# Reordered products in the very last expert step, with its own ScalarE and VectorE tails, and a fused relu-times-weight in the gate logits

A Trainium2 kernel in raw Bass, reviewed for correctness before it was run.

## The reference

~~~python
import numpy as np
import jax
import jax.numpy as jnp
def _softmax(x, axis=-1):
    return jax.nn.softmax(x, axis=axis)
def _gelu(x):
    return jax.nn.gelu(x, approximate=True)
def _silu(x):
    return jax.nn.silu(x)
def _sigmoid(x):
    return jax.nn.sigmoid(x)
def _layernorm(x, axis=-1, eps=1e-05):
    m = jnp.mean(x, axis=axis, keepdims=True)
    v = jnp.var(x, axis=axis, keepdims=True)
    return (x - m) / jnp.sqrt(v + eps)
def _scatter_add(tgt, idx, src, axis=0):
    return tgt.at[idx].add(src)
def _segment_sum(src, seg, n):
    return jax.ops.segment_sum(src, seg, n)
kernel_name = 'mk_cond_resid_d1_seqx_r2_c23976'
def setup_inputs(seed: int=0):
    np.random.seed(seed)
    _w = jnp.asarray
    def _rec_inputs():
        import jax
        import jax.numpy as jnp
        _rk = jax.random.key(seed)
        x = -0.0003929 + 0.9999 * jax.random.normal(jax.random.fold_in(_rk, 1), (8, 512, 512), jnp.float32)
        _lenS = 512 - jax.random.randint(jax.random.fold_in(_rk, 7), (8,), 0, max(1, 512 // 4) + 1, jnp.int32)
        _lenS2 = 512 - jax.random.randint(jax.random.fold_in(_rk, 8), (8,), 0, max(1, 512 // 4) + 1, jnp.int32)
        itok_B_0_2 = jax.random.randint(jax.random.fold_in(_rk, 11), (8,), 0, 3, jnp.int32)
        return (x, itok_B_0_2)
    x, itok_B_0_2 = _rec_inputs()
    def _L0_cond_setup():
        import jax, jax.numpy as jnp
        import numpy as np
        D_MODEL = 512
        D_FF = 2048
        N_EXPERTS = 5
        BATCH = 8
        SEQ = 1024
        def _gated_ffn(x, wi0, wi1, wo):
            g = jax.nn.gelu(x @ wi0, approximate=True)
            l = x @ wi1
            return g * l @ wo
        key = jax.random.key(seed)
        ks = jax.random.split(key, 12)
        s = 0.02
        inp = {'hidden_states': jax.random.normal(ks[0], (BATCH, SEQ, D_MODEL), jnp.float32), 'type_label': jax.random.randint(ks[1], (BATCH,), 0, N_EXPERTS, jnp.int32), 'Wi0': jax.random.normal(ks[2], (N_EXPERTS, D_MODEL, D_FF), jnp.float32) * s, 'Wi1': jax.random.normal(ks[3], (N_EXPERTS, D_MODEL, D_FF), jnp.float32) * s, 'Wo': jax.random.normal(ks[4], (N_EXPERTS, D_FF, D_MODEL), jnp.float32) * s, 'sWi0': jax.random.normal(ks[5], (D_MODEL, D_FF), jnp.float32) * s, 'sWi1': jax.random.normal(ks[6], (D_MODEL, D_FF), jnp.float32) * s, 'sWo': jax.random.normal(ks[7], (D_FF, D_MODEL), jnp.float32) * s, 'g0': jax.random.normal(ks[8], (2 * D_MODEL, D_MODEL), jnp.float32) * s, 'g1': jax.random.normal(ks[9], (D_MODEL, 2), jnp.float32) * s}
        return inp
    _L0_cond_all = _L0_cond_setup()
    _L0_cond_in = {k: v for k, v in _L0_cond_all.items() if k in ('Wi0', 'Wi1', 'Wo', 'sWi0', 'sWi1', 'sWo', 'g0', 'g1')}
    del _L0_cond_all
    return {'x': x, 'itok_B_0_2': itok_B_0_2, 'L0_cond_Wi0': _L0_cond_in['Wi0'], 'L0_cond_Wi1': _L0_cond_in['Wi1'], 'L0_cond_Wo': _L0_cond_in['Wo'], 'L0_cond_sWi0': _L0_cond_in['sWi0'], 'L0_cond_sWi1': _L0_cond_in['sWi1'], 'L0_cond_sWo': _L0_cond_in['sWo'], 'L0_cond_g0': _L0_cond_in['g0'], 'L0_cond_g1': _L0_cond_in['g1']}
def reference(x, itok_B_0_2, L0_cond_Wi0, L0_cond_Wi1, L0_cond_Wo, L0_cond_sWi0, L0_cond_sWi1, L0_cond_sWo, L0_cond_g0, L0_cond_g1):
    import jax
    import jax.numpy as jnp
    def _L0_cond_ref(hidden_states, type_label, Wi0, Wi1, Wo, sWi0, sWi1, sWo, g0, g1):
        import jax, jax.numpy as jnp
        import numpy as np
        D_MODEL = 512
        D_FF = 2048
        N_EXPERTS = 5
        BATCH = 8
        SEQ = 1024
        def _gated_ffn(x, wi0, wi1, wo):
            g = jax.nn.gelu(x @ wi0, approximate=True)
            l = x @ wi1
            return g * l @ wo
        share_out = _gated_ffn(hidden_states, sWi0, sWi1, sWo)
        wi0 = Wi0[type_label]
        wi1 = Wi1[type_label]
        wo = Wo[type_label]
        hg = jax.nn.gelu(jnp.einsum('bsd,bdf->bsf', hidden_states, wi0), approximate=True)
        hl = jnp.einsum('bsd,bdf->bsf', hidden_states, wi1)
        expert_out = jnp.einsum('bsf,bfd->bsd', hg * hl, wo)
        gate_in = jnp.concatenate([expert_out[:, 0], share_out[:, 0]], axis=-1)
        weights = jax.nn.softmax(jax.nn.relu(gate_in @ g0) @ g1, axis=-1)
        w0 = weights[:, 0][:, None, None]
        w1 = weights[:, 1][:, None, None]
        return expert_out * w0 + share_out * w1
    x = x + _L0_cond_ref(x, itok_B_0_2, L0_cond_Wi0, L0_cond_Wi1, L0_cond_Wo, L0_cond_sWi0, L0_cond_sWi1, L0_cond_sWo, L0_cond_g0, L0_cond_g1)
    return x
_drawn_inputs = setup_inputs
def setup_inputs(seed=0):
    import zlib
    import numpy as np
    out = dict(_drawn_inputs(seed))
    spreads = {}
    factors = {'L0_cond_g0': 8.0, 'L0_cond_g1': 8.0}
    for name, (base, spread) in spreads.items():
        noise = np.random.default_rng([zlib.crc32(name.encode()), seed]).standard_normal(out[name].shape)
        drawn = base * np.exp(spread * noise) if base else spread * noise
        out[name] = jnp.asarray(drawn.astype(out[name].dtype))
    for name, factor in factors.items():
        out[name] = (out[name] * factor).astype(out[name].dtype)
    return out
~~~

## The kernel before

This version passed the check below.

Parts that the change does not touch are left out, as marked.

~~~python
from contextlib import ExitStack
import concourse.bass as bass
from concourse import mybir
F32 = mybir.dt.float32
F32R = mybir.dt.float32r
I32 = mybir.dt.int32
ALU = mybir.AluOpType
ACT = mybir.ActivationFunctionType
AX = mybir.AxisListType
RADD = bass.bass_isa.ReduceOp.add
P = 128
HALF = 256
IDLE_MATMULS = 20
HI, LO = 0, 1
EXPERT, SHARED = 0, 1
GATE, LIN = 0, 1
P5, P1, P6, P2, P7, P3, P4 = range(7)
PRODUCTS = 7
GROUPS = [(0, 4), (4, 6), (6, 7)]
LAST_OF = (P2, P3, P4)
PASSES = [(LO, HI), (HI, LO), (HI, HI)]
STEPS = 8
PAIR_STEPS = 3 * STEPS
PAIR_TURNS = 4 * STEPS
# ... lines 25 to 55 left out
def build(nc, x_cols, x_rows, labels, experts, shared, g0_rows, g1_rows, out):
    BATCH, _, KC, TOK = x_cols.shape
    N_EXPERTS, CHUNKS, _, CHUNK_W = experts.shape
    D = KC * P
    MC = TOK // P
    WI = 2 * D
    NC = g0_rows.shape[1]
    PAIRS = BATCH // 2
    N_STEPS = PAIRS * PAIR_STEPS
    N_TURNS = PAIRS * PAIR_TURNS
    PAIR_ADDS = 2 * STEPS * MC
    assert CHUNK_W == WI + D and KC == 4 and MC == 4 and TOK == 2 * HALF and CHUNKS == 2 * STEPS and BATCH % 2 == 0
    with ExitStack() as ctx:
        def sb(name, shape, dt=F32):
            return ctx.enter_context(nc.sbuf_tensor(name, shape, dt))
        def sem(name):
            return ctx.enter_context(nc.semaphore(name))
# ... lines 73 to 78 left out
        act = sb("act", [P, 2, 2, TOK])
        lin = sb("lin", [P, 2, 2, HALF])
        p5 = sb("p5", [P, 2, HALF])
        hs = [sb(f"hid{p}", [P, 2, 2, TOK], F32R) for p in "hl"]
        s_out = sb("s_out", [P, 2, MC, D])
        g0_sb = sb("g0_sb", [P, NC, D])
        g1_sb = sb("g1_sb", [P, 2, NC])
        gate_row = sb("gate_row", [P, 2, D])
        gate_sum = sb("gate_sum", [P, 2, NC])
        gate_act = sb("gate_act", [P, NC])
        logit_prod = sb("logit_prod", [P, 2, NC])
        logit_part = sb("logit_part", [P, 2])
        logits = sb("logits", [P, 2])
        minus_max = sb("minus_max", [P, 1])
        exp_warm = sb("exp_warm", [P, 1])
        gate_exp = sb("gate_exp", [P, 2])
        gate_den = sb("gate_den", [P, 1])
        gate_inv = sb("gate_inv", [P, 1])
        gate_w = sb("gate_w", [P, 2])
# ... lines 98 to 103 left out
        LAST_ROWS = [(0, PRODUCTS - MC), (PRODUCTS - MC, MC)]
        last_hs = [t[:, 0:2, :, :, :].rearrange("p f a k t -> p f (a k t)") for t in a_op]
        e_out = x_src[:, 0:MC, :, :].rearrange("p m k t -> p m (k t)")
        def bank(name):
            return ctx.enter_context(nc.psum_tensor(name, [P, 512], F32))
        ps_pv = ctx.enter_context(nc.psum_tensor("ps_pv", [P, 2, 512], F32))
# ... lines 110 to 112 left out
        ps_outs = ctx.enter_context(nc.psum_tensor("ps_outs", [P, MC, 512], F32))
        ps_out = [ps_outs[:, m, :] for m in range(MC)]
        def halves(ps):
            return ps.rearrange("p (a t) -> p a t", a=2)
        w_loaded = [sem(f"w_loaded{s}") for s in range(2)]
# ... lines 118 to 144 left out
        gelu_done = sem("gelu_done")
        product_done = sem("product_done")
        hid_hi_done = sem("hid_hi_done")
        hid_ready = sem("hid_ready")
        down_done = sem("down_done")
        added = sem("added")
        out_copied = sem("out_copied")
        row_spread = sem("row_spread")
        gate_prod_done = sem("gate_prod_done")
        gate_act_done = sem("gate_act_done")
        logits_part_done = sem("logits_part_done")
        logits_done = sem("logits_done")
        max_done = sem("max_done")
        exp_done = sem("exp_done")
        weight_step = sem("weight_step")
        mixed = sem("mixed")
        last_down_done = sem("last_down_done")
        last_mixed = sem("last_mixed")
        negative_copied = sem("negative_copied")
        rows_added = sem("rows_added")
        block = ctx.enter_context(nc.Block())
        def schedule(expert_pass, shared_pass):
            for pair in range(PAIRS):
                n0 = pair * PAIR_STEPS
                expert_pass(2 * pair, n0)
                shared_pass(2 * pair, n0 + STEPS)
                expert_pass(2 * pair + 1, n0 + 2 * STEPS)
        A_PLACE = {(0, 0): P1, (0, 1): P2, (1, 0): P7, (1, 1): P4}
        B_PLACE = {(0, 0): P1, (0, 1): P7, (1, 0): P2, (1, 1): P3}
        @block.sync
        def _(sp):
# ... lines 176 to 199 left out
            def load_last_rows():
                sp.wait_ge(x_ready, x_splits(BATCH - 1, 2))
                for to, (m0, m1) in zip(last_rows, LAST_ROWS):
                    sp.dma_start(to, x_rows[BATCH - 1][:, m0:m1, :]).then_inc(last_rows_loaded, 16)
            def store(b):
                sp.dma_start(out[bass.ds(b, 1)].rearrange("b p m d -> (b p) m d"), s_out[:, b % 2, :, :]
# ... lines 206 to 242 left out
            def expert_pass(b, n0):
# ... lines 244 to 248 left out
                for c in range(STEPS):
                    next_a(n0 + c)
                    if c == 1 and b > 0:
                        sp.wait_ge(gate_prod_done, (b - 1) * 2 * NC + NC)
                        load_gate(EXPERT)
                    if c == 2 and b > 0:
                        sp.wait_ge(gate_prod_done, b * 2 * NC)
                        load_rows(b - 1)
                    if c == 4 and b > 0:
                        sp.wait_ge(mixed, b * 2 - 1)
                        load_gate(SHARED)
                    if c == 3 and b == 0:
                        sp.dma_start(g1_sb[:, :, :], g1_rows).then_inc(gate_weights_loaded, 16)
                        load_gate(SHARED)
                    if c == 5:
# ... lines 264 to 271 left out
                    if c == 6 and last:
                        sp.wait_ge(gate_prod_done, b * 2 * NC + NC)
                        load_gate(EXPERT)
                        load_last_rows()
# ... lines 276 to 279 left out
                    next_a(n0 + c)
                    next_wo(n0 + c)
            schedule(expert_pass, shared_pass)
            for m in range(MC):
                sp.wait_ge(last_mixed, m + 1)
                sp.dma_start(out[BATCH - 1, :, m, :], s_out[:, 1, m, :]).then_inc(out_stored, 16)
            sp.wait_ge(out_stored, 16 * (BATCH - 1 + MC))
        @block.tensor
        def _(pe):
            def columns(a, i, j, h, ps, start):
                for k in range(2):
                    for q, (ap, xp) in enumerate(PASSES):
                        mm = nc.tensor.matmul(ps[:, a * HALF:(a + 1) * HALF], a_op[ap][:, i, a, k, :],
                                              x_op[xp][:, j, k, h, :],
                                              start=(start and a == 0 and k == 0 and q == 0),
                                              stop=(a == 1 and k == 1 and q == 2), skip_group_check=True)
                return mm
            def product(i, j, h, ps, start):
                columns(GATE, i, j, h, ps, start)
                return columns(LIN, i, j, h, ps, start)
            def wide_product(i, a, ps, start):
                for k in range(2):
                    for q, (ap, xp) in enumerate(PASSES):
                        mm = nc.tensor.matmul(ps, a_op[ap][:, i, a, k, :],
                                              x_op[xp][:, i, k, :, :].rearrange("p h t -> p (h t)"),
                                              start=(start and k == 0 and q == 0), stop=(k == 1 and q == 2),
                                              skip_group_check=True)
                return mm
            def down(m, s, start, stop, hidden):
# ... lines 309 to 314 left out
            hidden_of = [[t[:, h, :, :] for t in hs] for h in range(2)]
            def direct(i, j, ps, start, order, columns=(GATE, LIN)):
                for q, (ap, xp, ready) in enumerate(order):
                    for done, count in ready:
# ... lines 319 to 356 left out
            def shared_tile(m, h, b, n):
# ... lines 358 to 360 left out
                else:
                    pe.wait_ge(added, b // 2 * PAIR_ADDS + row * MC - MC + (m + 1))
                down(m, n % 2, True, True, hidden_of[h]).then_inc(down_done, 1)
            def expert_step(n, c, b):
                t = first_turn(n)
                h = b % 2
                def operands(i):
                    if i in (P1, P7, P4):
                        pe.wait_ge(a_ready, 6 if n == 1 and i == P1 else a_splits(n, (P1, P7, P4).index(i)))
                    if n == 1 and i == P6:
                        pe.wait_ge(a_ready, a_splits(1, 0))
                    if n > 1 and c == 0 and i == P1:
                        pe.wait_ge(x_ready, x_splits(b, 2))
                    if n == 1 and i in (P5, P6, P7, P4):
                        pe.wait_ge(x_ready, {P5: 5, P6: 6, P7: 7, P4: 8}[i])
                operands(P1)
                c11_taken(t - 1)
                product(P1, P1, h, ps_c11, True).then_inc(p_done[P1], 1)
                operands(P5)
                if n > 1:
                    pe.wait_ge(c12_done, t - 1)
                product(P5, P5, h, ps_p5, True).then_inc(p_done[P5], 1)
                operands(P6)
                pe.wait_ge(p1_copied, t)
                product(P6, P6, h, ps_v, False).then_inc(p_done[P6], 1)
                product(P2, P2, h, ps_c11, False).then_inc(p_done[P2], 1)
                operands(P7)
                pe.wait_ge(v_copied, t)
                product(P7, P7, h, ps_v, False).then_inc(p_done[P7], 1)
                if n == N_STEPS - 1:
                    return
                product(P3, P3, h, ps_p5, False).then_inc(p_done[P3], 1)
                pe.wait_ge(hid_ready, n)
                pe.wait_ge(wo_ready, n)
                if c == 0 and h == 1:
                    for hb in range(2):
                        for m in range(MC):
                            shared_tile(m, hb, b - 1, n - 1)
                else:
                    if n == 1:
                        pe.wait_ge(product_done, 2)
                    of = b - 1 if c == 0 else b
                    for m in range(MC):
                        expert_tile(m, of, n - 1)
                operands(P4)
                pe.wait_ge(u_copied, t)
                product(P4, P4, h, ps_c21, False).then_inc(p_done[P4], 1)
            def shared_turn(n, c, b, a):
                t = first_turn(n) + a
# ... lines 410 to 413 left out
                c11_taken(t - 1)
                wide_product(P1, a, ps_c11[:, :], True).then_inc(p_done[P1], 1)
                pe.wait_ge(c12_done, t - 1)
                wide_product(P5, a, ps_p5, True).then_inc(p_done[P5], 1)
                pe.wait_ge(p1_copied, t)
                wide_product(P6, a, ps_v, False).then_inc(p_done[P6], 1)
                wide_product(P2, a, ps_c11[:, :], False).then_inc(p_done[P2], 1)
                if a == GATE:
                    pe.wait_ge(a_ready, a_splits(n, 1))
                pe.wait_ge(v_copied, t)
                wide_product(P7, a, ps_v, False).then_inc(p_done[P7], 1)
                wide_product(P3, a, ps_p5, False).then_inc(p_done[P3], 1)
                if a == (GATE if c > 0 else LIN):
                    pe.wait_ge(hid_ready, n)
                    pe.wait_ge(wo_ready, n)
                for m in range(MC):
# ... lines 430 to 433 left out
                if a == GATE:
                    pe.wait_ge(a_ready, a_splits(n, 2))
                pe.wait_ge(u_copied, t)
                wide_product(P4, a, ps_c21[:, :], False).then_inc(p_done[P4], 1)
            def expert_pass(b, n0):
                for c in range(1 if b == 0 else 0, STEPS):
                    expert_step(n0 + c, c, b)
            def shared_pass(b, n0):
                for c in range(STEPS):
                    shared_turn(n0 + c, c, b, GATE)
                    shared_turn(n0 + c, c, b, LIN)
            pe.wait_ge(idle_ready, 1)
            for i in range(IDLE_MATMULS):
                nc.tensor.matmul(ps_v, idle[:, 0:P], idle[:, :], start=True, stop=True)
            first_step()
            schedule(expert_pass, shared_pass)
            n, t, b = N_STEPS - 1, N_TURNS - 1, BATCH - 1
            columns(GATE, P3, P3, 1, ps_p5, False)
            pe.wait_ge(a_ready, a_splits(n, 2))
            pe.wait_ge(u_copied, t)
            product(P4, P4, 1, ps_c21, False).then_inc(p_done[P4], 1)
            columns(LIN, P3, P3, 1, ps_p5, False).then_inc(p_done[P3], 1)
            pe.wait_ge(hid_ready, n)
            pe.wait_ge(wo_ready, N_STEPS)
            expert_tile(0, b, n - 1)
            pe.wait_ge(hid_ready, N_STEPS)
            down(0, 1, False, True, last_hs).then_inc(last_down_done, 1)
            expert_tile(1, b, n - 1)
            pe.wait_ge(hid_ready, N_STEPS + 1)
            down(1, 1, False, True, last_hs).then_inc(last_down_done, 1)
            for m in range(2, MC):
                expert_tile(m, b, n - 1)
            pe.wait_ge(hid_ready, N_STEPS + 2)
            for m in range(2, MC):
                down(m, 1, False, True, last_hs).then_inc(last_down_done, 1)
        @block.scalar
        def _(sc):
            def a_hi(m, g):
                if m == 1:
                    sc.wait_ge(direct_done, 4)
                else:
                    sc.wait_ge(p_done[LAST_OF[g]], last_turn(m - 1))
                sc.wait_ge(sums_done, m * 3 - (1 if g == 0 else 0))
                i, j = GROUPS[g]
                nc.scalar.copy(a_op[HI][:, i:j, :, :, :], a_src[m % 2][:, i:j, :, :, :]).then_inc(a_hi_done, 1)
            def x_hi(b, g, t):
                if t > 0:
                    sc.wait_ge(p_done[P4], t)
                sc.wait_ge(x_sums_done, b * 4 + (3 if g == 0 else 4))
                i, j = GROUPS[g]
                nc.scalar.copy(x_op[HI][:, i:j, :, b % 2, :], x_src[:, i:j, :, :]).then_inc(x_hi_done, 1)
            def first_a_hi(i):
                sc.wait_ge(first_a[i], 16)
                nc.scalar.copy(a_op[HI][:, i, :, :, :], a_src[0][:, i, :, :, :]).then_inc(a_hi_done, 1)
            def second_a_hi(i):
                sc.wait_ge(direct_done, 2)
                sc.wait_ge(sums_done, i // 2 + 1)
                nc.scalar.copy(a_op[HI][:, i:i + 2, :, :, :], a_src[1][:, i:i + 2, :, :, :]).then_inc(a_hi_done, 1)
            def first_x_hi(i):
                if i in first_b:
                    sc.wait_ge(first_b[i], 16)
                nc.scalar.copy(x_op[HI][:, i, :, 0, :], x_src[:, i, :, :]).then_inc(x_hi_done, 1)
            def wo_hi(n):
                sc.wait_ge(wo_loaded, n * 32 + 32)
                if n > 1:
                    sc.wait_ge(down_done, downs(down_turn(n - 2)))
                nc.scalar.copy(wo[n % 2][HI][:, :, :], raw_wo[:, :, :]).then_inc(wo_hi_done, 1)
            def hid_hi(n):
                sc.wait_ge(product_done, products(last_turn(n) + 1))
                if n > 0:
                    sc.wait_ge(down_done, downs(down_turn(n - 1)))
                if is_wide(n):
                    nc.scalar.copy(hs[HI][:, :, :, :], act[:, :, :, :]).then_inc(hid_hi_done, 1)
                else:
                    nc.scalar.copy(hs[HI][:, 0, :, :], act[:, LIN, :, :]).then_inc(hid_hi_done, 1)
            def last_hid_hi(t0, t1):
                sc.wait_ge(product_done, products(N_TURNS) - (1 if t1 <= HALF else 0))
                sc.wait_ge(p_done[P5], N_TURNS - 1)
                nc.scalar.copy(last_hs[HI][:, :, t0:t1], act[:, LIN, :, t0:t1]).then_inc(hid_hi_done, 1)
            def gelu(to, of):
                nc.scalar.activation(to, of, ACT.Gelu_apprx_tanh).then_inc(gelu_done, 1)
            def c21_gelu(t):
                if is_lin(t):
                    return
                if t > 0:
                    sc.wait_ge(p_done[P4], t)
                if is_gate(t):
                    gelu(act[:, :, 1, 0:HALF], halves(ps_c21[:, :]))
                else:
                    gelu(act[:, GATE, 1, 0:HALF], ps_c21[:, 0:HALF])
            def c21_taken(t):
                if is_gate(t):
                    sc.wait_ge(gelu_done, gelus(t) + 3)
                else:
                    sc.wait_ge(product_done, products(t) + 3)
            def copy_out(m, b, t):
                sc.wait_ge(down_done, downs(t) - MC + (m + 1))
                nc.scalar.copy(e_out[:, m, :], ps_out[m]).then_inc(out_copied, 1)
            def negative(m):
                sc.wait_ge(added, PAIRS * PAIR_ADDS - MC + (m + 1))
                nc.scalar.activation(ps_out[m], s_out[:, 1, m, :], ACT.Copy, scale=-1.0).then_inc(negative_copied, 1)
            def copies_out(b, t):
                sc.wait_ge(x_ready, x_splits(b + 1, 2))
                for m in range(MC):
                    copy_out(m, b, t)
            def first_step():
                sc.wait_ge(idle_ready, 1)
                nc.scalar.activation(exp_warm[:, :], idle[:, 0:1], ACT.Gelu_apprx_tanh)
                for i in (P1, P2):
                    first_x_hi(i)
                for a in (GATE, LIN):
                    sc.wait_ge(first_a11[a], 16)
                    nc.scalar.copy(a_op[HI][:, P1, a, :, :], a_src[0][:, P1, a, :, :]).then_inc(a_hi_done, 1)
                first_a_hi(P2)
                for i in (P7, P3):
# ... lines 549 to 561 left out
            def copy_p1(t):
                sc.wait_ge(p_done[P1], t)
                if t > 1:
                    sc.wait_ge(c22_done, t - 1)
                    sc.wait_ge(c12_done, t - 1)
                nc.scalar.copy(ps_v, ps_c11[:, :]).then_inc(p1_copied, 1)
            def save_p5(t):
                sc.wait_ge(p_done[P5], t)
                nc.scalar.copy(p5[:, :, :], halves(ps_p5)).then_inc(p5_saved, 1)
            def copy_v(t):
                sc.wait_ge(p_done[P6], t)
                sc.wait_ge(p5_saved, t)
                nc.scalar.copy(ps_p5, ps_v).then_inc(v_copied, 1)
            def copy_u(t):
                sc.wait_ge(p_done[P7], t)
                c21_taken(t - 1)
                nc.scalar.copy(ps_c21[:, :], ps_v).then_inc(u_copied, 1)
            def expert_step(n, c, b):
                t = first_turn(n)
                very_last = n == N_STEPS - 1
                new_x = b < BATCH - 1
                t0 = t - c - 1
                c21_gelu(t - 1)
                copy_p1(t)
                if n == 1:
                    a_hi(1, 1)
                    sc.wait_ge(x_sums_done, 4)
                    nc.scalar.copy(x_op[HI][:, P7, :, 0, :], x_src[:, P7, :, :]).then_inc(x_hi_done, 1)
                    save_p5(t)
                else:
                    hid_hi(n - 1)
                    save_p5(t)
                copy_v(t)
                if n == 1:
                    hid_hi(0)
                if b == BATCH - 1 and c == 1:
                    for m in range(MC):
                        negative(m)
                a_hi(n, 2)
                if n == 1:
                    first_x_hi(P4)
                if new_x and c == STEPS - 1:
                    x_hi(b + 1, 1, t0)
                    x_hi(b + 1, 2, t0)
                sc.wait_ge(p_done[P2], t)
                if is_wide(n - 1):
                    sc.wait_ge(hid_ready, n)
                gelu(act[:, GATE, 0, 0:HALF], ps_c11[:, 0:HALF])
                copy_u(t)
                if not very_last:
                    a_hi(n + 1, 0)
                else:
                    wo_hi(n)
                    c21_gelu(t)
                    last_hid_hi(0, P)
                    last_hid_hi(P, HALF)
                sc.wait_ge(c22_done, t)
                sc.wait_ge(c12_done, t)
                gelu(act[:, GATE, :, HALF:TOK], act[:, GATE, :, HALF:TOK])
                if new_x and c == STEPS - 2:
                    x_hi(b + 1, 0, t0)
                if not very_last:
                    a_hi(n + 1, 1)
                    wo_hi(n)
                if b > 0 and c == 3:
                    exponentials(b - 1)
                if b > 0 and b % 2 == 0 and c == 0:
                    copies_out(b - 1, t)
            def shared_gate(n, c, b):
                t = first_turn(n)
                c21_gelu(t - 1)
                copy_p1(t)
                hid_hi(n - 1)
                save_p5(t)
                copy_v(t)
                a_hi(n, 2)
                sc.wait_ge(p_done[P2], t)
                sc.wait_ge(hid_ready, n)
                gelu(act[:, :, 0, 0:HALF], halves(ps_c11[:, :]))
                copy_u(t)
                sc.wait_ge(c22_done, t)
                sc.wait_ge(c12_done, t)
                gelu(act[:, :, :, HALF:TOK], act[:, :, :, HALF:TOK])
                wo_hi(n)
# ... lines 646 to 673 left out
        def _(dve):
# ... lines 675 to 711 left out
            def difference(i, one, other):
                nc.vector.tensor_tensor(x_src[:, i, :, :], x_src[:, one, :, :], x_src[:, other, :, :], ALU.subtract
                                        ).then_inc(x_sums_done, 1)
            def wo_lo(n):
                dve.wait_ge(wo_hi_done, n + 1)
                lo(wo[n % 2][LO][:, :, :], raw_wo[:, :, :], wo[n % 2][HI][:, :, :], wo_ready)
            def hid_lo(n):
                dve.wait_ge(hid_hi_done, n + 1)
                if is_wide(n):
                    lo(hs[LO][:, :, :, :], act[:, :, :, :], hs[HI][:, :, :, :], hid_ready)
                else:
                    lo(hs[LO][:, 0, :, :], act[:, LIN, :, :], hs[HI][:, 0, :, :], hid_ready)
            def last_hid_lo(t0, t1, count):
                dve.wait_ge(hid_hi_done, count)
                lo(last_hs[LO][:, :, t0:t1], act[:, LIN, :, t0:t1], last_hs[HI][:, :, t0:t1], hid_ready)
            def c11_product(t):
                if is_lin(t):
                    dve.wait_ge(gelu_done, gelus(t - 1) + 1)
                    dve.wait_ge(p_done[P2], t)
                    nc.vector.tensor_tensor(act[:, :, 0, 0:HALF], act[:, :, 0, 0:HALF], halves(ps_c11[:, :]), ALU.mult
                                            ).then_inc(product_done, 1)
                else:
                    dve.wait_ge(gelu_done, gelus(t) + 1)
                    nc.vector.tensor_tensor(act[:, LIN, 0, 0:HALF], act[:, GATE, 0, 0:HALF], ps_c11[:, HALF:2 * HALF],
                                            ALU.mult).then_inc(product_done, 1)
            def c21_product(t):
                if is_gate(t):
                    return
                if is_lin(t):
                    dve.wait_ge(gelu_done, gelus(t))
                    dve.wait_ge(p_done[P4], t)
                    nc.vector.tensor_tensor(act[:, :, 1, 0:HALF], act[:, :, 1, 0:HALF], halves(ps_c21[:, :]), ALU.mult
                                            ).then_inc(product_done, 1)
                else:
                    dve.wait_ge(gelu_done, gelus(t) + 3)
                    nc.vector.tensor_tensor(act[:, LIN, 1, 0:HALF], act[:, GATE, 1, 0:HALF], ps_c21[:, HALF:2 * HALF],
                                            ALU.mult).then_inc(product_done, 1)
            def last_c21_product():
                t = N_TURNS - 1
                dve.wait_ge(gelu_done, gelus(t) + 2)
                nc.vector.tensor_tensor(act[:, LIN, 1, 0:HALF], act[:, GATE, 1, 0:HALF], ps_c21[:, HALF:2 * HALF], ALU.mult
                                        ).then_inc(product_done, 1)
            def rows_and_shared():
                dve.wait_ge(last_rows_loaded, 32)
                dve.wait_ge(added, PAIRS * PAIR_ADDS)
                for rows, (m0, m1) in zip(last_rows, LAST_ROWS):
                    nc.vector.tensor_tensor(rows, rows, s_out[:, 1, m0:m1, :], ALU.add).then_inc(rows_added, 1)
            def last_row():
                dve.wait_ge(last_down_done, 1)
                nc.vector.tensor_tensor(e_out[0:1, 0, :], ps_outs[0:1, 0, :], s_out[0:1, 1, 0, :], ALU.add
                                        ).then_inc(out_copied, 1)
            def c22(t, to):
                dve.wait_ge(u_copied, t)
                dve.wait_ge(p5_saved, t)
                nc.vector.tensor_tensor(to, halves(ps_v), p5[:, :, :], ALU.add).then_inc(c22_done, 1)
            def c12(t, to):
                dve.wait_ge(p_done[P3], t)
                nc.vector.tensor_tensor(to, halves(ps_p5), p5[:, :, :], ALU.add).then_inc(c12_done, 1)
            def add_tile(m, h, b, n, t, skip):
                dve.wait_ge(down_done, downs(t) - skip - MC + (m + 1))
                to = s_out[:, h, m, :]
                if n % STEPS == 0:
                    if b > 0:
                        dve.wait_ge(out_stored, (b - 2 + h) * 16 + 16)
                    nc.vector.tensor_copy(to, ps_out[m]).then_inc(added, 1)
                else:
                    dve.wait_ge(added, b // 2 * PAIR_ADDS + (n % STEPS * 2 + h - 2) * MC + (m + 1))
                    nc.vector.tensor_tensor(to, to, ps_out[m], ALU.add).then_inc(added, 1)
            def first_step():
                for n, i in enumerate((P1, P2)):
# ... lines 782 to 798 left out
                weight_sums(1, 0)
                weight_sums(1, 1)
                second_a_lo(P5, 6)
                second_a_lo(P6, 7)
                dve.wait_ge(gelu_done, 2)
                nc.vector.tensor_tensor(act[:, LIN, :, HALF:TOK], act[:, GATE, :, HALF:TOK], ps_outs[:, 0:2, HALF:2 * HALF],
                                        ALU.mult).then_inc(product_done, 1)
                weight_sums(1, 2)
                difference(P7, P3, P7)
            def expert_step(n, c, b):
                t = first_turn(n)
                very_last = n == N_STEPS - 1
                new_x = b < BATCH - 1
                after_shared = b % 2 == 1 and c == 0
                c21_product(t - 1)
                if n == 1:
                    a_lo(1, 1)
                    first_x_lo(P7, 7)
                    wo_lo(0)
                    hid_lo(0)
                if not very_last:
                    weight_sums(n + 1, 0)
                    weight_sums(n + 1, 1)
                if very_last:
                    rows_and_shared()
                if n > 1:
                    hid_lo(n - 1)
                if not very_last:
                    weight_sums(n + 1, 2)
                a_lo(n, 2)
                if n == 1:
                    first_x_lo(P4, 8)
                between(b, c)
                dve.wait_ge(hid_ready, n)
                c11_product(t)
                c22(t, act[:, :, 1, HALF:TOK])
                if very_last:
                    wo_lo(n)
                    last_c21_product()
                    last_hid_lo(0, P, N_STEPS)
                c12(t, act[:, :, 0, HALF:TOK])
                if very_last:
                    last_hid_lo(P, HALF, N_STEPS + 1)
                if after_shared:
                    add_tile(0, 0, b - 1, n - 1, t, MC)
                if not very_last:
                    a_lo(n + 1, 0)
                if after_shared:
                    for m in range(1, MC):
                        add_tile(m, 0, b - 1, n - 1, t, MC)
                dve.wait_ge(gelu_done, gelus(t) + (3 if very_last else 2))
                nc.vector.tensor_tensor(act[:, LIN, :, HALF:TOK], act[:, LIN, :, HALF:TOK], act[:, GATE, :, HALF:TOK],
                                        ALU.mult).then_inc(product_done, 1)
                if new_x and c == STEPS - 2:
                    x_lo(b + 1, 0)
                if not very_last:
                    a_lo(n + 1, 1)
                    wo_lo(n)
                if after_shared:
                    for m in range(MC):
                        add_tile(m, 1, b - 1, n - 1, t, 0)
            def between(b, c):
                if b > 0:
                    if c == 1:
                        gate_half(b - 1, 0)
                    if c == 2:
                        gate_half(b - 1, 1)
# ... lines 866 to 878 left out
            def shared_gate(n, c, b):
# ... lines 880 to 885 left out
                a_lo(n, 2)
                dve.wait_ge(hid_ready, n)
                c22(t, act[:, :, 1, HALF:TOK])
                c12(t, act[:, :, 0, HALF:TOK])
# ... lines 890 to 893 left out
            def shared_lin(n, c, b):
                t = last_turn(n)
                c11_product(t)
                dve.wait_ge(product_done, products(t) + 1)
                c22(t, lin[:, :, 1, :])
                c12(t, lin[:, :, 0, :])
                dve.wait_ge(c22_done, t)
                dve.wait_ge(c12_done, t)
                dve.wait_ge(gelu_done, gelus(t - 1) + 2)
                nc.vector.tensor_tensor(act[:, :, :, HALF:TOK], act[:, :, :, HALF:TOK], lin[:, :, :, :], ALU.mult
                                        ).then_inc(product_done, 1)
                a_lo(n + 1, 0)
                if c > 0:
# ... lines 907 to 909 left out
            def gate_half(b, i):
                dve.wait_ge(gate_weights_loaded, (b * 2 + i + 2) * 16)
                dve.wait_ge(row_spread, b * 2 + (i + 1))
                for c in range(NC):
                    if i or c:
                        dve.wait_ge(gate_prod_done, b * (2 * NC) + (i * NC + c))
                    nc.vector.tensor_tensor_reduce(gate_prod, g0_sb[:, c, :], gate_row[:, i, :],
                                                   1.0, gate_sum[:, 0, c:c + 1] if i else 0.0, ALU.mult, ALU.add,
                                                   gate_sum[:, i, c:c + 1]).then_inc(gate_prod_done, 1)
            def gate_logits(b):
                dve.wait_ge(gate_prod_done, b * (2 * NC) + 2 * NC)
                nc.vector.tensor_scalar(gate_act[:, :], gate_sum[:, 1, :], 0.0, None, ALU.max).then_inc(gate_act_done, 1)
                dve.wait_ge(gate_act_done, b + 1)
                for c in range(2):
                    nc.vector.tensor_tensor_reduce(logit_prod[:, c, :], g1_sb[:, c, :], gate_act[:, :], 1.0, 0.0,
                                                   ALU.mult, ALU.add, logit_part[:, c:c + 1]
                                                   ).then_inc(logits_part_done, 1)
            def shift_logits(b):
                dve.wait_ge(logits_done, b + 1)
                nc.vector.tensor_reduce(minus_max[:, :], logits[:, :], AX.X, ALU.max, negate=True).then_inc(max_done, 1)
            def gate_weights(b):
                dve.wait_ge(exp_done, b + 1)
                nc.vector.reciprocal(gate_inv[:, :], gate_den[:, :]).then_inc(weight_step, 1)
                dve.wait_ge(weight_step, b * 2 + 1)
                nc.vector.tensor_scalar(gate_w[:, :], gate_exp[:, :], gate_inv[:, 0:1], None, ALU.mult
# ... lines 935 to 942 left out
            def combine_expert(b):
                dve.wait_ge(mixed, b * 2 + 1)
                dve.wait_ge(out_copied, (b + 1) * MC)
                nc.vector.scalar_tensor_tensor(s_out[:, b % 2, :, :], e_out[:, :, :], gate_w[:, EXPERT:EXPERT + 1],
                                               s_out[:, b % 2, :, :], ALU.mult, ALU.add).then_inc(mixed, 1)
            def expert_pass(b, n0):
                for c in range(1 if b == 0 else 0, STEPS):
                    expert_step(n0 + c, c, b)
            def shared_pass(b, n0):
                for c in range(STEPS):
                    shared_gate(n0 + c, c, b)
                    shared_lin(n0 + c, c, b)
            nc.vector.memset(idle[:, :], 0.0).then_inc(idle_ready, 1)
            first_step()
            schedule(expert_pass, shared_pass)
# ... lines 958 to 1003 left out
def kernel(x, itok_B_0_2, L0_cond_Wi0, L0_cond_Wi1, L0_cond_Wo, L0_cond_sWi0, L0_cond_sWi1, L0_cond_sWo,
# ... lines 1005 to 1010 left out
    BATCH, TOK, D = x.shape
    E, _, F = L0_cond_Wi0.shape
    KC, MC, CHUNKS, NC = D // P, TOK // P, F // P, D // P
# ... lines 1014 to 1030 left out
    args = [nc.dram_tensor(name, a.shape, mb.dt.from_np(a.dtype), kind="ExternalInput").ap()
            for name, a in arrays.items()]
    out = nc.dram_tensor("out", by_row.shape, mb.dt.from_np(x.dtype), kind="ExternalOutput").ap()
# ... lines 1034 to 1037 left out
~~~

## The change

The last expert step has no following step to hide its tail, so its seven products are reordered. P4 goes into its own PSUM bank early, without waiting for the copy of U. ScalarE copies P4 to SBUF and VectorE adds U there, so C21's gelu and product start while P2 and P3 still run; C11 follows, then C12 and C22. VectorE's general step body loses its last-step branches, but for an early exit to `last_step`. The gate logits fold the relu and the multiply-reduce into one `scalar_tensor_tensor` with an accumulator output, which removes `gate_act` and its semaphore.

~~~diff
--- before.py
+++ after.py
@@ -84,9 +84,8 @@
         g0_sb = sb("g0_sb", [P, NC, D])
         g1_sb = sb("g1_sb", [P, 2, NC])
         gate_row = sb("gate_row", [P, 2, D])
         gate_sum = sb("gate_sum", [P, 2, NC])
-        gate_act = sb("gate_act", [P, NC])
         logit_prod = sb("logit_prod", [P, 2, NC])
         logit_part = sb("logit_part", [P, 2])
         logits = sb("logits", [P, 2])
         minus_max = sb("minus_max", [P, 1])
@@ -150,9 +149,8 @@
         added = sem("added")
         out_copied = sem("out_copied")
         row_spread = sem("row_spread")
         gate_prod_done = sem("gate_prod_done")
-        gate_act_done = sem("gate_act_done")
         logits_part_done = sem("logits_part_done")
         logits_done = sem("logits_done")
         max_done = sem("max_done")
         exp_done = sem("exp_done")
@@ -160,8 +158,10 @@
         mixed = sem("mixed")
         last_down_done = sem("last_down_done")
         last_mixed = sem("last_mixed")
         negative_copied = sem("negative_copied")
+        p4_copied = sem("p4_copied")
+        c21_summed = sem("c21_summed")
         rows_added = sem("rows_added")
         block = ctx.enter_context(nc.Block())
         def schedule(expert_pass, shared_pass):
             for pair in range(PAIRS):
@@ -285,19 +285,17 @@
                 sp.dma_start(out[BATCH - 1, :, m, :], s_out[:, 1, m, :]).then_inc(out_stored, 16)
             sp.wait_ge(out_stored, 16 * (BATCH - 1 + MC))
         @block.tensor
         def _(pe):
-            def columns(a, i, j, h, ps, start):
-                for k in range(2):
-                    for q, (ap, xp) in enumerate(PASSES):
-                        mm = nc.tensor.matmul(ps[:, a * HALF:(a + 1) * HALF], a_op[ap][:, i, a, k, :],
-                                              x_op[xp][:, j, k, h, :],
-                                              start=(start and a == 0 and k == 0 and q == 0),
-                                              stop=(a == 1 and k == 1 and q == 2), skip_group_check=True)
+            def product(i, j, h, ps, start):
+                for a in (GATE, LIN):
+                    for k in range(2):
+                        for q, (ap, xp) in enumerate(PASSES):
+                            mm = nc.tensor.matmul(ps[:, a * HALF:(a + 1) * HALF], a_op[ap][:, i, a, k, :],
+                                                  x_op[xp][:, j, k, h, :],
+                                                  start=(start and a == 0 and k == 0 and q == 0),
+                                                  stop=(a == 1 and k == 1 and q == 2), skip_group_check=True)
                 return mm
-            def product(i, j, h, ps, start):
-                columns(GATE, i, j, h, ps, start)
-                return columns(LIN, i, j, h, ps, start)
             def wide_product(i, a, ps, start):
                 for k in range(2):
                     for q, (ap, xp) in enumerate(PASSES):
                         mm = nc.tensor.matmul(ps, a_op[ap][:, i, a, k, :],
@@ -382,14 +380,14 @@
                 product(P5, P5, h, ps_p5, True).then_inc(p_done[P5], 1)
                 operands(P6)
                 pe.wait_ge(p1_copied, t)
                 product(P6, P6, h, ps_v, False).then_inc(p_done[P6], 1)
+                if n == N_STEPS - 1:
+                    return
                 product(P2, P2, h, ps_c11, False).then_inc(p_done[P2], 1)
                 operands(P7)
                 pe.wait_ge(v_copied, t)
                 product(P7, P7, h, ps_v, False).then_inc(p_done[P7], 1)
-                if n == N_STEPS - 1:
-                    return
                 product(P3, P3, h, ps_p5, False).then_inc(p_done[P3], 1)
                 pe.wait_ge(hid_ready, n)
                 pe.wait_ge(wo_ready, n)
                 if c == 0 and h == 1:
@@ -447,13 +445,15 @@
                 nc.tensor.matmul(ps_v, idle[:, 0:P], idle[:, :], start=True, stop=True)
             first_step()
             schedule(expert_pass, shared_pass)
             n, t, b = N_STEPS - 1, N_TURNS - 1, BATCH - 1
-            columns(GATE, P3, P3, 1, ps_p5, False)
             pe.wait_ge(a_ready, a_splits(n, 2))
-            pe.wait_ge(u_copied, t)
-            product(P4, P4, 1, ps_c21, False).then_inc(p_done[P4], 1)
-            columns(LIN, P3, P3, 1, ps_p5, False).then_inc(p_done[P3], 1)
+            pe.wait_ge(product_done, products(t))
+            product(P4, P4, 1, ps_c21, True).then_inc(p_done[P4], 1)
+            pe.wait_ge(v_copied, t)
+            product(P7, P7, 1, ps_v, False).then_inc(p_done[P7], 1)
+            product(P2, P2, 1, ps_c11, False).then_inc(p_done[P2], 1)
+            product(P3, P3, 1, ps_p5, False).then_inc(p_done[P3], 1)
             pe.wait_ge(hid_ready, n)
             pe.wait_ge(wo_ready, N_STEPS)
             expert_tile(0, b, n - 1)
             pe.wait_ge(hid_ready, N_STEPS)
@@ -528,8 +528,22 @@
                     sc.wait_ge(product_done, products(t) + 3)
             def copy_out(m, b, t):
                 sc.wait_ge(down_done, downs(t) - MC + (m + 1))
                 nc.scalar.copy(e_out[:, m, :], ps_out[m]).then_inc(out_copied, 1)
+            def last_gelus(n, t):
+                wo_hi(n)
+                sc.wait_ge(p_done[P4], t + 1)
+                sc.wait_ge(hid_ready, n)
+                nc.scalar.copy(act[:, :, 1, 0:HALF], halves(ps_c21[:, :])).then_inc(p4_copied, 1)
+                sc.wait_ge(c21_summed, 1)
+                gelu(act[:, GATE, 1, 0:HALF], act[:, GATE, 1, 0:HALF])
+                sc.wait_ge(p_done[P2], t)
+                gelu(act[:, GATE, 0, 0:HALF], ps_c11[:, 0:HALF])
+                last_hid_hi(0, P)
+                last_hid_hi(P, HALF)
+                sc.wait_ge(c22_done, t)
+                sc.wait_ge(c12_done, t)
+                gelu(act[:, GATE, :, HALF:TOK], act[:, GATE, :, HALF:TOK])
             def negative(m):
                 sc.wait_ge(added, PAIRS * PAIR_ADDS - MC + (m + 1))
                 nc.scalar.activation(ps_out[m], s_out[:, 1, m, :], ACT.Copy, scale=-1.0).then_inc(negative_copied, 1)
             def copies_out(b, t):
@@ -581,8 +595,10 @@
                 very_last = n == N_STEPS - 1
                 new_x = b < BATCH - 1
                 t0 = t - c - 1
                 c21_gelu(t - 1)
+                if very_last:
+                    a_hi(n, 2)
                 copy_p1(t)
                 if n == 1:
                     a_hi(1, 1)
                     sc.wait_ge(x_sums_done, 4)
@@ -596,8 +612,11 @@
                     hid_hi(0)
                 if b == BATCH - 1 and c == 1:
                     for m in range(MC):
                         negative(m)
+                if very_last:
+                    last_gelus(n, t)
+                    return
                 a_hi(n, 2)
                 if n == 1:
                     first_x_hi(P4)
                 if new_x and c == STEPS - 1:
@@ -607,23 +626,16 @@
                 if is_wide(n - 1):
                     sc.wait_ge(hid_ready, n)
                 gelu(act[:, GATE, 0, 0:HALF], ps_c11[:, 0:HALF])
                 copy_u(t)
-                if not very_last:
-                    a_hi(n + 1, 0)
-                else:
-                    wo_hi(n)
-                    c21_gelu(t)
-                    last_hid_hi(0, P)
-                    last_hid_hi(P, HALF)
+                a_hi(n + 1, 0)
                 sc.wait_ge(c22_done, t)
                 sc.wait_ge(c12_done, t)
                 gelu(act[:, GATE, :, HALF:TOK], act[:, GATE, :, HALF:TOK])
                 if new_x and c == STEPS - 2:
                     x_hi(b + 1, 0, t0)
-                if not very_last:
-                    a_hi(n + 1, 1)
-                    wo_hi(n)
+                a_hi(n + 1, 1)
+                wo_hi(n)
                 if b > 0 and c == 3:
                     exponentials(b - 1)
                 if b > 0 and b % 2 == 0 and c == 0:
                     copies_out(b - 1, t)
@@ -745,13 +757,8 @@
                 else:
                     dve.wait_ge(gelu_done, gelus(t) + 3)
                     nc.vector.tensor_tensor(act[:, LIN, 1, 0:HALF], act[:, GATE, 1, 0:HALF], ps_c21[:, HALF:2 * HALF],
                                             ALU.mult).then_inc(product_done, 1)
-            def last_c21_product():
-                t = N_TURNS - 1
-                dve.wait_ge(gelu_done, gelus(t) + 2)
-                nc.vector.tensor_tensor(act[:, LIN, 1, 0:HALF], act[:, GATE, 1, 0:HALF], ps_c21[:, HALF:2 * HALF], ALU.mult
-                                        ).then_inc(product_done, 1)
             def rows_and_shared():
                 dve.wait_ge(last_rows_loaded, 32)
                 dve.wait_ge(added, PAIRS * PAIR_ADDS)
                 for rows, (m0, m1) in zip(last_rows, LAST_ROWS):
@@ -804,57 +811,74 @@
                 nc.vector.tensor_tensor(act[:, LIN, :, HALF:TOK], act[:, GATE, :, HALF:TOK], ps_outs[:, 0:2, HALF:2 * HALF],
                                         ALU.mult).then_inc(product_done, 1)
                 weight_sums(1, 2)
                 difference(P7, P3, P7)
+            def last_step(n):
+                t = N_TURNS - 1
+                c21_product(t - 1)
+                a_lo(n, 2)
+                rows_and_shared()
+                hid_lo(n - 1)
+                wo_lo(n)
+                dve.wait_ge(p4_copied, 1)
+                dve.wait_ge(p_done[P7], t)
+                for a in (GATE, LIN):
+                    to = act[:, a, 1, 0:HALF]
+                    nc.vector.tensor_tensor(to, to, ps_v[:, a * HALF:(a + 1) * HALF], ALU.add).then_inc(c21_summed, 1)
+                dve.wait_ge(c21_summed, 2)
+                dve.wait_ge(gelu_done, gelus(t) + 1)
+                to = act[:, LIN, 1, 0:HALF]
+                nc.vector.tensor_tensor(to, to, act[:, GATE, 1, 0:HALF], ALU.mult).then_inc(product_done, 1)
+                dve.wait_ge(p5_saved, t)
+                nc.vector.tensor_tensor(act[:, :, 1, HALF:TOK], halves(ps_v), p5[:, :, :], ALU.add).then_inc(c22_done, 1)
+                dve.wait_ge(gelu_done, gelus(t) + 2)
+                nc.vector.tensor_tensor(act[:, LIN, 0, 0:HALF], act[:, GATE, 0, 0:HALF], ps_c11[:, HALF:2 * HALF], ALU.mult
+                                        ).then_inc(product_done, 1)
+                last_hid_lo(0, P, N_STEPS)
+                c12(t, act[:, :, 0, HALF:TOK])
+                last_hid_lo(P, HALF, N_STEPS + 1)
+                dve.wait_ge(gelu_done, gelus(t) + 3)
+                nc.vector.tensor_tensor(act[:, LIN, :, HALF:TOK], act[:, LIN, :, HALF:TOK], act[:, GATE, :, HALF:TOK],
+                                        ALU.mult).then_inc(product_done, 1)
             def expert_step(n, c, b):
+                if n == N_STEPS - 1:
+                    last_step(n)
+                    return
                 t = first_turn(n)
-                very_last = n == N_STEPS - 1
                 new_x = b < BATCH - 1
                 after_shared = b % 2 == 1 and c == 0
                 c21_product(t - 1)
                 if n == 1:
                     a_lo(1, 1)
                     first_x_lo(P7, 7)
                     wo_lo(0)
                     hid_lo(0)
-                if not very_last:
-                    weight_sums(n + 1, 0)
-                    weight_sums(n + 1, 1)
-                if very_last:
-                    rows_and_shared()
+                weight_sums(n + 1, 0)
+                weight_sums(n + 1, 1)
                 if n > 1:
                     hid_lo(n - 1)
-                if not very_last:
-                    weight_sums(n + 1, 2)
+                weight_sums(n + 1, 2)
                 a_lo(n, 2)
                 if n == 1:
                     first_x_lo(P4, 8)
                 between(b, c)
                 dve.wait_ge(hid_ready, n)
                 c11_product(t)
                 c22(t, act[:, :, 1, HALF:TOK])
-                if very_last:
-                    wo_lo(n)
-                    last_c21_product()
-                    last_hid_lo(0, P, N_STEPS)
                 c12(t, act[:, :, 0, HALF:TOK])
-                if very_last:
-                    last_hid_lo(P, HALF, N_STEPS + 1)
                 if after_shared:
                     add_tile(0, 0, b - 1, n - 1, t, MC)
-                if not very_last:
-                    a_lo(n + 1, 0)
+                a_lo(n + 1, 0)
                 if after_shared:
                     for m in range(1, MC):
                         add_tile(m, 0, b - 1, n - 1, t, MC)
-                dve.wait_ge(gelu_done, gelus(t) + (3 if very_last else 2))
+                dve.wait_ge(gelu_done, gelus(t) + 2)
                 nc.vector.tensor_tensor(act[:, LIN, :, HALF:TOK], act[:, LIN, :, HALF:TOK], act[:, GATE, :, HALF:TOK],
                                         ALU.mult).then_inc(product_done, 1)
                 if new_x and c == STEPS - 2:
                     x_lo(b + 1, 0)
-                if not very_last:
-                    a_lo(n + 1, 1)
-                    wo_lo(n)
+                a_lo(n + 1, 1)
+                wo_lo(n)
                 if after_shared:
                     for m in range(MC):
                         add_tile(m, 1, b - 1, n - 1, t, 0)
             def between(b, c):
@@ -917,13 +941,11 @@
                                                    1.0, gate_sum[:, 0, c:c + 1] if i else 0.0, ALU.mult, ALU.add,
                                                    gate_sum[:, i, c:c + 1]).then_inc(gate_prod_done, 1)
             def gate_logits(b):
                 dve.wait_ge(gate_prod_done, b * (2 * NC) + 2 * NC)
-                nc.vector.tensor_scalar(gate_act[:, :], gate_sum[:, 1, :], 0.0, None, ALU.max).then_inc(gate_act_done, 1)
-                dve.wait_ge(gate_act_done, b + 1)
                 for c in range(2):
-                    nc.vector.tensor_tensor_reduce(logit_prod[:, c, :], g1_sb[:, c, :], gate_act[:, :], 1.0, 0.0,
-                                                   ALU.mult, ALU.add, logit_part[:, c:c + 1]
+                    nc.vector.scalar_tensor_tensor(logit_prod[:, c, :], gate_sum[:, 1, :], 0.0, g1_sb[:, c, :],
+                                                   ALU.max, ALU.mult, accum_out=logit_part[:, c:c + 1]
                                                    ).then_inc(logits_part_done, 1)
             def shift_logits(b):
                 dve.wait_ge(logits_done, b + 1)
                 nc.vector.tensor_reduce(minus_max[:, :], logits[:, :], AX.X, ALU.max, negate=True).then_inc(max_done, 1)
~~~

## The check

The check is the build for the chip, then a run in the instruction-level simulator with its race detector on. The run must end, and the outputs must be finite and agree with the reference within bounds. The ways it can end:

A. it passes
B. a data race: two accesses to the same memory (SBUF, PSUM or DRAM) that nothing orders, a PSUM bank conflict among them
C. a semaphore race: a wait that different increments can meet, or an increment or clear that is not ordered with a wait and can change what the wait sees
D. deadlock or hang: instructions wait on each other for ever, whether the build finds the cycle, the simulator stops, or the run times out
E. NaN or inf turns up in an output or on the way
F. wrong values: finite, but they differ from the reference by more than the check allows
G. a read of memory that was never written or still holds another tile's data, or an access out of bounds
H. the build refuses the kernel: no space, an operand or instruction that the hardware rules do not allow, or a check of the builder such as low-precision accumulation
I. the chip stops the program with an error

## The review, before the run

Sizes: BATCH 8, so PAIRS 4, N_STEPS 96, N_TURNS 128. The last step is n = 95, t = 127.

**PSUM order in the new tail**
- `ps_c21`: P4 now starts a fresh group. `pe.wait_ge(product_done, products(t))` covers the last reader, `c21_product(t - 1)`, which itself waits for the gelu. The first matmul clears the bank's written-bits, so the LIN half overwrites. Safe.
- `ps_v`: P7 waits `v_copied`, so ScalarE has finished reading. VectorE reads after `p_done[P7], t`. Safe.
- `ps_c11`: P2 follows `p1_copied` in PE order; its readers wait for `p_done[P2], t` or a later gelu. Safe.
- `ps_p5`: P3 follows `v_copied`; `c12` waits for `p_done[P3], t`. Safe.
- P7 and P3 operands: `a_splits(n, 2)` covers the earlier splits. ScalarE's `a_hi(n, 2)` needs P4 of turn 126, already issued. Safe.

**SBUF order**
- The copy into `act[:, :, 1, 0:HALF]` waits `hid_ready, n`, so `hid_lo(n - 1)` has finished reading.
- `last_hs` overlays P5 and P1 of `a_op`; `last_hid_hi` waits `p_done[P5], N_TURNS - 1`. Safe.
- Gelu order is C21, C11, then the right half. VectorE waits +1, +2, +3 in that order. Consistent.
- `c21_summed` reaches 2. ScalarE needs 1 (GATE), VectorE needs 2. Consistent.

**Gate logits**
- `gate_sum` is complete at `gate_prod_done` b·2NC + 2NC. The next overwrite comes after `logits_done`. The open points are whether the builder takes `accum_out` here and whether it sums.

**p_done[P4], the least trusted place**

`last_gelus` has `sc.wait_ge(p_done[P4], t + 1)`, and t is `first_turn(n)` = 127, so it asks for 128.

The increments are as follows.
- Turn 0 is the direct first step. It signals through `direct_done`, as `a_hi` shows for m == 1.
- Expert steps give 8·8 − 1 = 63 turns, because `expert_pass` starts at c = 1 for b = 0.
- Shared passes give 4·8·2 = 64 turns.
- Each of these 127 turns adds one. The last expert step's P4 is the one issued in the PE tail, since `expert_step` returns after P6.

The total is therefore 127.

The first step's body is partly hidden, so a hidden increment must be ruled out. `c21_gelu(t)` reads turn t's P4 after `sc.wait_ge(p_done[P4], t)`. `a_hi(m, 2)` overwrites P4's operand after `last_turn(m - 1)`. With an extra increment from turn 0, `c21_gelu(t)` would pass one turn early and race with PE, yet the earlier version passed the race detector. So the count after turn t is exactly t. The neighbouring waits agree: `p_done[P2], t` and `p_done[P7], t`.

ScalarE therefore waits for a 128th increment that no instruction issues. VectorE stops at `dve.wait_ge(p4_copied, 1)`. PE finishes P7, P2 and P3. It passes `hid_ready` 95 and `wo_ready` 96, because `wo_hi(n)` and `wo_lo(n)` come before the stuck points. It runs `expert_tile(0, ...)` and stops at `hid_ready` 96, which only `last_hid_lo` would supply. SP stops at `last_mixed` 1. Nothing can move.

Nothing changed ahead of this point looks like a race that would be reported first. Wrong values from the gate could only show in the final comparison, which is not reached.

Chances: A 4%, B 2%, C 1%, D 88%, E 0.5%, F 2%, G 0.5%, H 2%, I 0%.

Forecast: D

## The result

The version deadlocked.

~~~text
DeadlockException: Deadlock detected!
simulate(): machine quiescent with 42 timeline(s) still parked — deadlock:
  core 0 I-15284: parked on DeviceAcquire { device: Engine { engine: PE, component: WAIT_STAGE }, role: OTHER, parts: DeviceParts { mask: 65535, mode: 0 } }
  core 0 I-15284: parked on SemWait { wait: SyncWait { sync_type: semaphore, id: 144, ant_name: Some("hid_ready"), wait_mode: sem_ge_imm, wait_value: Some(96), wait_reg: None }, receive_overhead_ns: 29 }
  core 0 I-15285: parked on DeviceAcquire { device: Engine { engine: PE, component: WAIT_STAGE }, role: OTHER, parts: DeviceParts { mask: 65535, mode: 0 } }
  core 0 I-15286: parked on DeviceAcquire { device: Engine { engine: PE, component: WAIT_STAGE }, role: OTHER, parts: DeviceParts { mask: 65535, mode: 0 } }
  core 0 I-15287: parked on DeviceAcquire { device: Engine { engine: PE, component: WAIT_STAGE }, role: OTHER, parts: DeviceParts { mask: 65535, mode: 0 } }
  core 0 I-15288: parked on DeviceAcquire { device: Engine { engine: PE, component: WAIT_STAGE }, role: OTHER, parts: DeviceParts { mask: 65535, mode: 0 } }
  core 0 I-15289: parked on DeviceAcquire { device: Engine { engine: PE, component: WAIT_STAGE }, role: OTHER, parts: DeviceParts { mask: 65535, mode: 0 } }
  core 0 I-15290: parked on DeviceAcquire { device: Engine { engine: PE, component: WAIT_STAGE }, role: OTHER, parts: DeviceParts { mask: 65535, mode: 0 } }
  core 0 I-15291: parked on DeviceAcquire { device: Engine { engine: PE, component: WAIT_STAGE }, role: OTHER, parts: DeviceParts { mask: 65535, mode: 0 } }
  core 0 I-153
~~~

## The repair

A later version passed the same check. Against the failing version:

~~~diff
--- before.py
+++ after.py
@@ -525,19 +525,19 @@
                 if is_gate(t):
                     sc.wait_ge(gelu_done, gelus(t) + 3)
                 else:
                     sc.wait_ge(product_done, products(t) + 3)
             def copy_out(m, b, t):
                 sc.wait_ge(down_done, downs(t) - MC + (m + 1))
                 nc.scalar.copy(e_out[:, m, :], ps_out[m]).then_inc(out_copied, 1)
             def last_gelus(n, t):
                 wo_hi(n)
-                sc.wait_ge(p_done[P4], t + 1)
+                sc.wait_ge(p_done[P4], t)
                 sc.wait_ge(hid_ready, n)
                 nc.scalar.copy(act[:, :, 1, 0:HALF], halves(ps_c21[:, :])).then_inc(p4_copied, 1)
                 sc.wait_ge(c21_summed, 1)
                 gelu(act[:, GATE, 1, 0:HALF], act[:, GATE, 1, 0:HALF])
                 sc.wait_ge(p_done[P2], t)
                 gelu(act[:, GATE, 0, 0:HALF], ps_c11[:, 0:HALF])
                 last_hid_hi(0, P)
                 last_hid_hi(P, HALF)
                 sc.wait_ge(c22_done, t)
~~~

## Why

**The fault.** The line is in `last_gelus`: `sc.wait_ge(p_done[P4], t + 1)`. Here `t` is `first_turn(n)` for `n = N_STEPS - 1`. That is 127, the same number as `N_TURNS - 1`, so the wait asks for 128.

**The count.** `p_done[P4]` does not count turn 0.
- `expert_pass` runs `for c in range(1 if b == 0 else 0, STEPS)`, so the eight expert passes give 8·8 − 1 = 63 turns.
- The four shared passes give 4·8·2 = 64 turns.
- Each of these 127 turns has one P4 with `.then_inc(p_done[P4], 1)`. For the last expert step that P4 is in the PE tail, because `expert_step` now returns after P6.

After turn t the count is t. The other waits agree: `c21_gelu(t)` uses `sc.wait_ge(p_done[P4], t)`, and the new tail uses `p_done[P2], t` and `p_done[P7], t`.

**Code order on each engine.**
- ScalarE: `wo_hi(n)`, the wait for 128, the copy that increments `p4_copied`, then `last_hid_hi`.
- VectorE: `hid_lo(n - 1)`, `wo_lo(n)`, `dve.wait_ge(p4_copied, 1)`, and later `last_hid_lo`.
- PE: P4 (the 127th increment), P7, P2, P3, `pe.wait_ge(hid_ready, n)`, `pe.wait_ge(wo_ready, N_STEPS)`, `expert_tile(0, b, n - 1)`, then `pe.wait_ge(hid_ready, N_STEPS)`.

PE gets past `hid_ready` 95 and `wo_ready` 96, since both are supplied ahead of the stuck points. It then waits for `hid_ready` 96, which only `last_hid_lo` on VectorE can give. VectorE waits for `p4_copied`, which comes from ScalarE. ScalarE waits for a P4 increment that stands nowhere in the program. This chain ends in a missing increment and is not a cycle.

The tool shows PE parked on `hid_ready` with `wait_value: Some(96)`, as this predicts. The other instructions parked on PE's `WAIT_STAGE` are queued behind it.

**The repair.** The one changed line is `sc.wait_ge(p_done[P4], t)`. It asks for 127, the count reached when the tail's own P4 completes. The copy from `ps_c21` is therefore still ordered after the matmuls that fill it. This is a cure: the wait keeps its purpose, and the version passed with the race detector on and the outputs compared.

The two runs also pin the count. With only that line different, 128 is never reached and 127 is. The rest of the change stayed in the passing version: the new PE order, `last_step`, `c21_summed` and the fused gate logits. None of it caused the failure.

**Not settled.** The printed tool text is cut off before any ScalarE or VectorE entry, so it does not show the `p_done[P4]` wait itself. PE's first step is partly left out. That it adds nothing to `p_done[P4]` follows from the neighbouring waits and the two results.

## On a chip

The chip would hang too: a semaphore wait for 128 with only 127 increments in the program cannot be met, and the last row's output would never be stored. This rests on the code's counts and on the Trainium skill's page "Debugging Trainium Hangs", which lists unsatisfiable semaphore waits among the causes of kernel-level hangs. No chip run is shown.

## The review in hindsight

The review was right. The deciding step was turning `sc.wait_ge(p_done[P4], t + 1)` into numbers: 63 expert turns plus 64 shared turns make 127 increments against a wait for 128.

It closed the gap left by the partly hidden first step with an argument from the earlier version. An extra increment there would have let `c21_gelu(t)` run one turn early, in a version that had passed the race detector. It then followed the stall to PE and named the wait that the tool printed, `hid_ready` 96.

It left one point open, whether `scalar_tensor_tensor` with `accum_out` is accepted and sums. The repaired version kept those lines and passed, so the build takes them and the outputs stay within the check's bounds.

## What to carry to other kernels

When a tail is rewritten with new semaphore waits, count the increments of each semaphore over the whole program and set the total against the largest wait value. A last-iteration wait has no later iteration to supply a missing increment, so a wait there that asks for one increment too many becomes a hang. Check whether the first iteration signals the same semaphore, and compare a new wait with older waits on it for the same event. The parked instruction that the tool prints may be several engines away from the wrong wait, so follow the chain until it reaches a wait that nothing can meet or closes into a cycle.
